# A change to a kernel

A Trainium2 kernel in raw Bass. Each change is traced through the code before it is run; then its result is given, and at the end why.

## The inputs

From the reference program:

~~~python
kernel_name = 'mk_sandwich_d2_jaxref_r8_55eb37'
~~~

The reference program's inputs, by name, type and shape:

~~~text
L0_attn_x: float32 [2, 1024, 256]
L0_attn_wq: float32 [256, 256]
L0_attn_wk: float32 [256, 64]
L0_attn_wv: float32 [256, 64]
L0_attn_wo: float32 [256, 256]
L0_ffn_W_fc: float32 [1024, 256]
L0_ffn_W_proj: float32 [256, 1024]
L1_attn_W_in: float32 [256, 1216]
L1_attn_W_out: float32 [512, 256]
L1_attn_dt_bias: float32 [64]
L1_attn_A_log: float32 [64]
L1_attn_D_param: float32 [64]
L1_attn_B_bias: float32 [64, 64]
L1_attn_C_bias: float32 [64, 64]
L1_attn_rope_freqs: float32 [64, 32]
L1_attn_norm_w: float32 [512]
L1_ffn_factors: float32 [8, 256, 256]
L1_ffn_bias: float32 [256]
~~~

## The kernel

This version passes the check below. Parts that the changes do not touch are left out, as marked.

~~~python
from contextlib import ExitStack
import numpy as np
import concourse.bass as bass
from concourse import mybir
F32 = mybir.dt.float32
BF16 = mybir.dt.bfloat16
I32 = mybir.dt.int32
ALU = mybir.AluOpType
ACT = mybir.ActivationFunctionType
AX = mybir.AxisListType.X
P = 128
BLOCKS = 4
ARENA = 39168
C = 256
KC = C // P
EPS_LN = 1e-5
H0, G0, D0, WIN = 16, 4, 16, 32
HPG = H0 // G0
SPLIT = 6 * D0
NEG = -1e30
QX_BANKS = ((0, 1, 2), (3, 6, 7))
MAX_BANKS = (0, 1, 5)
EPS_FF = float(np.finfo(np.float32).eps)
HID, GROUP = 1024, 64
HK = HID // P
HEADS, HD, NS = 64, 8, 64
DI = HEADS * HD
ROT = NS // 2
EPS_SS = 1e-6
Q = 64
PAIRS = HEADS // 2
ROUND = 1.5 * 2.0 ** 23
RANK = 8
def attention_plan(NT):
    def pieces(i):
        n = i + 1
        if n <= 4:
            nh = 4 // n
            return [(h, nh, 0, n) for h in range(0, H0, nh)]
        nh = 4 // (n - 4)
        return [p for h in range(0, H0, nh) for p in [(q, 1, 0, 4) for q in range(h, h + nh)] + [(h, nh, 4, n - 4)]]
# ... lines 42 to 69 left out
    def __init__(self, region):
        self.region, self.used = region, 0
    def take(self, *shape, dt=F32, parts=P):
        n = int(np.prod(shape))
        words = n if dt == F32 else (n + 1) // 2
        flat = self.region[0:parts, self.used:self.used + words]
        self.used += words
        if dt != F32:
            flat = flat.bitcast(dt)
        assert self.used <= self.region.shape[1], self.used
        if len(shape) == 1:
            return flat
        names = "abcdef"[:len(shape)]
        return flat.rearrange(f"p ({' '.join(names)}) -> p {' '.join(names)}", **dict(zip(names, shape)))
def build(nc, x, wq, wk, wv, wo, w_fc, w_proj, w_in, w_out, dt_bias, a_log, d_param, b_bias, c_bias, freqs, norm_w,
          factors, bias, ident_d, cos_d, sin_d, masks_d, reset_d, pick_d, spread_d, steps_d, heads_d, out):
    NB, T, _ = x.shape
    NT = T // P
# ... lines 88 to 91 left out
    with ctx:
        def sb(name, shape, dt=F32):
            return ctx.enter_context(nc.sbuf_tensor(name, shape, dt))
        def sem(name):
            return ctx.enter_context(nc.semaphore(name))
        PS = ctx.enter_context(nc.psum_tensor("PS", [P, 8, 512], F32))
        def psb(bank, n=1):
            return PS[:, bank, :].bitcast(BF16)
# ... lines 100 to 113 left out
        dpar = sb("dpar", [P, HEADS])
# ... lines 115 to 118 left out
        X = sb("X", [P, NT, C])
        S = sb("S", [P, NT, C])
        XN = S
        XT = sb("XT", [P, KC, T])
# ... lines 123 to 134 left out
        arena = Arena(region)
        def sb(name, shape, dt=F32):
            return arena.take(*shape[1:], dt=dt, parts=shape[0])
        QT = sb("QT", [SPLIT + 3, H0, T], BF16)
        KT = sb("KT", [SPLIT + 3, G0, T], BF16)
        V = sb("V", [P, NT, G0, 32])
        VW = sb("VW", [P, NT, G0, 32])
        QK = sb("QK", [P, 2, 20, D0])
        RA = sb("RA", [P, 20, D0])
        RB = sb("RB", [P, 20, D0])
# ... lines 145 to 147 left out
        QX = sb("QX", [P, 2, 20, 6, D0], BF16)
        MB = sb("MB", [P, H0, 2])
        NM = sb("NM", [P, H0])
        NR = sb("NR", [P, H0])
        MX = sb("MX", [P, 3, H0], BF16)
        MS = sb("MS", [3 * H0, P], BF16)
        ML = sb("ML", [P, H0])
        PL = sb("PL", [P, H0 * WIN])
        PLE = sb("PLE", [P, H0 * WIN])
        PLT = sb("PLT", [P, H0 * WIN])
        PB = sb("PB", [P, 2 * G0, 512])
        OG = sb("OG", [P, 512])
        OL2 = sb("OL2", [P, 2, 512])
        RG = sb("RG", [P, 2, H0])
        AG = sb("AG", [P, C])
        AL = sb("AL", [P, C])
        AG2 = sb("AG2", [P, C])
        ATT = sb("ATT", [P, KC, P])
        attention_used = arena.used
        arena = Arena(region)
        hT = arena.take(HK, T)
        HQ = arena.take(HK, 512)
        RL = arena.take(2, 512)
        YF = arena.take(KC, 512)
        w1T = arena.take(KC, HID)
        w2T = arena.take(HK, C)
        w1T_d = nc.dram_tensor("w1T_scratch", (P, KC * HID), F32, kind="Internal").ap()
        w2T_d = nc.dram_tensor("w2T_scratch", (P, HK * C), F32, kind="Internal").ap()
        arena = Arena(region)
        fac = arena.take(KC, RANK, C)
        onesc = sbl("onesc", [P, 1])
# ... lines 179 to 181 left out
        TW = arena.take(2, 2048)
        TWB = arena.take(2, 2048, dt=BF16)
        TR = arena.take(2, 2048, dt=BF16)
        TA = arena.take(2, 2048)
        TG = arena.take(2, 32)
        TGB = arena.take(2, 32, dt=BF16)
        TH = arena.take(2, 2, 32)
# ... lines 189 to 191 left out
        FR = arena.take(2, ROT, parts=PAIRS)
        FP = arena.take(3, 2, ROT, dt=BF16, parts=PAIRS)
        alog = arena.take(1)
        masks_f = arena.take(2 * P + H0 * WIN)
        arena.used = max(arena.used, attention_used)
        TWT = arena.take(2, 2048)
        steps_f = TWT[0:112, 0, 0:T]
        heads_f = TWT[:, 1, 0:4 * P]
        FE = arena.take(3, 8, P, dt=BF16, parts=PAIRS)
        ones_b = arena.take(T, dt=BF16)
        setup_used = arena.used
        arena = Arena(region)
        XS = arena.take(NT, DI)
        XV = arena.take(4, T)
        DT8 = arena.take(NT, HEADS)
        DTW = arena.take(NT, HEADS)
        ELT = arena.take(NT, HEADS)
        CD = arena.take(PAIRS, T // Q)
        MV = arena.take(PAIRS // 4, T, dt=BF16)
        shared = arena.used
        BCD = arena.take(NT, 3 * NS)
        BSQ = arena.take(NT, 2 * NS)
        DTA = arena.take(NT, HEADS)
        DTE = arena.take(NT, HEADS)
        WT = arena.take(NT, HEADS)
        BD = arena.take(NT, 4, P)
        DT = arena.take(NT, 2, HEADS)
        CUM = arena.take(T)
        LH = arena.take(T)
        LRES = arena.take(T)
        LP = arena.take(3, T, dt=BF16)
        ELH = arena.take(T)
        WH = arena.take(T)
        LCH = arena.take(PAIRS, T // Q)
        RST = arena.take(T)
        prep_used = arena.used
        arena.used = shared
        ZB = arena.take(T)
# ... lines 230 to 235 left out
        BT = arena.take(2, NT, P)
        DD = arena.take(2, T)
        SS = arena.take(2, 16, 16)
        YT = arena.take(NT, 4, HD)
        YC = arena.take(2, 512)
        MT = S[:].rearrange("p t c -> p (t c)").rearrange("p (r t) -> p r t", r=2)
        arena.used = max(arena.used, setup_used, prep_used)
        DEC = arena.take(2, 16, 16)
        UI = arena.take(4, 2, 2, HD, NT)
        US = arena.take(2, NT, 2, 2, HD, 2)
        NL = arena.take(HEADS, Q, dt=BF16)
        steps = arena.take(T, dt=BF16)
        FZ = arena.take(PAIRS, P, dt=BF16)
        heads = arena.take(4, P, dt=BF16)
        arena.used = shared
        SZ = arena.take(2, DI)
        GT = arena.take(2, DI // P, P)
        GQ = arena.take(DI)
        parts_d = nc.dram_tensor("parts_scratch", (P, 4, T), BF16, kind="Internal").ap()
        turns_d = nc.dram_tensor("turns_scratch", (PAIRS, 3, 8, P), BF16, kind="Internal").ap()
        s_w = sem("weights_loaded")
        s_wt = sem("ff_weights_staged")
        s_wb = sem("bf16_identity_ready")
# ... lines 259 to 323 left out
        s_dt = sem("dt_ready")
        s_dtt = sem("dt_transposed")
        s_dtc = sem("dt_t_ready")
        s_rst = sem("reset_loaded")
        s_lh = sem("decays_ready")
        s_lp = sem("parts_ready")
        s_lc = sem("chunk_decays_masked")
        s_eh = sem("decay_exps_ready")
        s_tk = sem("decays_transposed")
        s_tkc = sem("decays_by_token_ready")
# ... lines 334 to 340 left out
        s_nl = sem("decay_weights_loaded")
        s_mv0 = sem("first_rows_loaded")
        s_mv = sem("rows_loaded")
        s_prep = sem("token_factors_ready")
# ... lines 345 to 355 left out
        s_u = sem("inputs_ready")
        s_zc = sem("chunk_sums_ready")
# ... lines 358 to 362 left out
        s_yt = sem("pair_out_t_ready")
# ... lines 364 to 374 left out
        NLOAD = 22
        NCONST = 2
        LAST = PAIRS // 4 - 1
        def at(b, n, back=0):
            return b * PAIRS + (max(n - back, -1) + 1 if isinstance(n, int) else n - back + 1)
        @block.sync
        def _(sp):
# ... lines 382 to 410 left out
            for k in range(4):
                for q in range(3):
                    r = 32 * q + 8 * k
                    sp.dma_start(FZ[r:r + 8].rearrange("r (i k) c -> r k i c", k=4)[:, k], rates[k, q]).then_inc(s_fz, 16)
            sp.dma_start(parts_d[:, 3, :], ones_b).then_inc(s_fz, 16)
            with sp.Fori(0, NB) as b:
                sp.wait_ge(s_out, b * 16)
                sp.dma_start(X[:], x[bass.ds(b, 1), :, :].rearrange("o (t p) c -> p (o t) c", p=P)).then_inc(s_x, 16)
                for i in range(NT):
                    sp.wait_ge(s_ms, b * NT + i + 1)
# ... lines 421 to 427 left out
                sp.wait_ge(s_s, b * BLOCKS * NT + 2 * NT)
                sp.dma_start(RST, reset_d).then_inc(s_rst, 16)
                sp.wait_ge(s_lp, b + 1)
                sp.dma_start(parts_d[:, 0:3, :], LP).then_inc(s_lps, 16)
                sp.wait_ge(s_lps, (b + 1) * 16)
                sp.wait_ge(s_fz, 13 * 16)
                cum = parts_d[0:HEADS].rearrange("(i q) a t -> (q a) i t", q=8)
                low = parts_d[HEADS:].rearrange("(i q) a t -> (q a) i t", q=8)
                for lo, hi, done in ((0, 1, s_mv0), (1, PAIRS // 4, s_mv)):
                    for q in range(3):
                        sp.dma_start(MV[32 * q:32 * q + 32, lo:hi], cum[:, lo:hi]).then_inc(done, 16)
                    sp.dma_start(MV[96:128, lo:hi], low[:, lo:hi]).then_inc(done, 16)
                    if lo == 0:
                        for a in range(3):
                            sp.dma_start(NL[64 + 16 * a:80 + 16 * a], parts_d[HEADS:, a].rearrange("h (k s) -> k h s", s=Q)
                                         ).then_inc(s_nl, 16)
                def swap(n, k):
                    sp.wait_ge(s_t1, at(b, n))
                    for q in range(4):
                        sp.dma_start(T2[32 * q:32 * q + 32, k % 2, :],
                                     T1[32 * (q ^ 1):32 * (q ^ 1) + 32, k % 2, :]).then_inc(s_t2[k % 2], 16)
                swap(0, 0)
                swap(1, 1)
                def slots(it, last):
                    for k in range(4):
                        if not (last and k >= 2):
                            swap(it * 4 + k + 2, k)
# ... lines 455 to 458 left out
                sp.wait_ge(s_res, b + 1)
                sp.dma_start(out[bass.ds(b, 1), :, :].rearrange("o (t p) c -> p (o t) c", p=P), X[:]).then_inc(s_out, 16)
            sp.wait_ge(s_out, 16 * NB)
        @block.gpsimd
        def _(pool):
# ... lines 464 to 504 left out
            with pool.Fori(0, NB) as b:
# ... lines 506 to 532 left out
                        nc.gpsimd.tensor_tensor(HQ[:, 0], HQ[:, 0], HQ[:, k], ALU.add)
                        pool.drain()
                    pool.drain().then_inc(s_hs, 1)
                def slots(it):
                    for k in range(4):
                        n, r = it * 4 + k, k % 2
                        pool.wait_ge(s_pm, at(b, n))
                        nc.gpsimd.tensor_tensor(PB1[:, r], PB1[:, r], PB2, ALU.add).then_inc(s_bb, 1)
                        nc.gpsimd.tensor_tensor(PC1[:, r], PC1[:, r], PC2, ALU.add).then_inc(s_bc, 1)
                slots(0)
                with pool.Fori(1, LAST) as it:
# ... lines 544 to 546 left out
        def _(act):
            def transposed_input(b, block):
                for i in range(NT):
                    act.wait_ge(s_xtp, b * BLOCKS * NT + block * NT + i + 1)
                    nc.scalar.copy(XT[:, :, i * P:(i + 1) * P],
                                   PS[:, 6 + i % 2, 0:KC * P].rearrange("p (k t) -> p k t", k=KC)).then_inc(s_xt, 1)
            act.wait_ge(s_w, 16 * NLOAD)
            nc.scalar.copy(identb[:], ident[:])
            nc.scalar.copy(masks[:], masks_f).then_inc(s_wb, 1)
            nc.scalar.activation(rate[64:128], alog[64:128], ACT.Exp)
            act.drain()
            nc.scalar.mul(rate[64:128], rate[64:128], -1.0).then_inc(s_na, 1)
            act.wait_ge(s_ex, 2)
            nc.scalar.copy(rows[:], PS[:, 4, 0:4 * PAIRS].rearrange("p (k r) -> p k r", k=4)).then_inc(s_rp, 1)
            for u in range(8):
                act.wait_ge(s_wtp, u + 1)
                nc.scalar.copy(TWT[:, u // 4, (u % 4) * 512:(u % 4 + 1) * 512], PS[:, u % 4, :]).then_inc(s_wtc, 1)
            act.wait_ge(s_wtc, 8)
            act.dma_start(w1T_d, TWT[:, 0]).then_inc(s_wts, 16)
# ... lines 566 to 570 left out
            with act.Fori(0, NB) as b:
# ... lines 572 to 633 left out
                for half in range(2):
# ... lines 635 to 645 left out
                    for c in range(KC):
                        act.wait_ge(s_yf, b * 4 + half * 2 + c + 1)
                        act.wait_ge(s_y, b * 4 + half * 2)
                        nc.scalar.copy(YF[:, c], PS[:, 5 + c, :]).then_inc(s_yfc, 1)
                    for j in range(2):
                        act.wait_ge(s_y, b * 4 + half * 2 + j + 1)
                        i = half * 4 + 2 * j
                        nc.scalar.copy(S[:, i:i + 2, :].rearrange("p t c -> p (t c)"), PS[:, (7, 5)[j], :]).then_inc(s_s, 2)
                transposed_input(b, 2)
                for i in range(NT):
                    act.wait_ge(s_in, b * NT + i + 1)
                    nc.scalar.copy(XS[:, i, :], PS[:, i % 2, :])
                    nc.scalar.copy(BCD[:, i, :], PS[:, 2 + i % 2, 0:3 * NS]).then_inc(s_inc, 1)
                act.wait_ge(s_ab, b + 1)
                nc.scalar.activation(DTE, DTA, ACT.Abs)
                act.drain()
                nc.scalar.activation(DTE, DTE, ACT.Exp, scale=-1.0)
                act.drain()
                nc.scalar.activation(DTE, DTE, ACT.Ln, bias=1.0).then_inc(s_lg, 1)
                act.wait_ge(s_lh, b + 1)
                nc.scalar.activation(ELH[64:128], LH[64:128], ACT.Exp)
                nc.scalar.activation(WH[64:128], WH[64:128], ACT.Exp).then_inc(s_eh, 1)
                act.wait_ge(s_tk, b + 1)
                nc.scalar.copy(ELT, PS[:, 1, :].rearrange("p (t h) -> p t h", t=NT))
                nc.scalar.activation(CD, PS[:, 3, :].rearrange("p (r k) -> p r k", r=PAIRS), ACT.Exp)
                nc.scalar.copy(WT, PS[:, 2, :].rearrange("p (t h) -> p t h", t=NT)).then_inc(s_tkc, 1)
                for i in range(NT):
                    act.wait_ge(s_bdt, b * NT + i + 1)
                    nc.scalar.copy(XV[:, :, i * P:(i + 1) * P],
                                   PS[:, 6 + i % 2, :].rearrange("p (k t) -> p k t", k=4)).then_inc(s_xv, 1)
                def whole_turns(n, k):
                    act.wait_ge(s_zm, at(b, n))
                    act.wait_ge(s_pm, at(b, n, 2))
                    nc.scalar.activation(T1[:, k % 2], PS[:, 0:2, :].rearrange("p k t -> p (k t)"), ACT.Identity,
                                         bias=roundc[:], scale=1.0).then_inc(s_tr, 1)
                def sines(n, k):
                    act.wait_ge(s_zw, at(b, n))
                    nc.scalar.activation(T1[:, k % 2], ZB, ACT.Sin, scale=-6.283185).then_inc(s_t1, 1)
                def spread_decays(n, k):
                    act.wait_ge(s_ss, at(b, n, 2))
                    nc.scalar.copy(DEC[:, k % 2, :, 1:16],
                                   CD[:, bass.ds(n, 1), 0:15].to_broadcast([P, 16, 15])).then_inc(s_d0, 1)
                def turn_copy(n, k, half):
                    act.wait_ge(s_tb, at(b, n, 1) * 2 + 1 + half)
                    act.wait_ge(s_zc, at(b, n, 2))
                    nc.scalar.copy(BT[:, k % 2, 4 * half:4 * half + 4].rearrange("p t n -> p (t n)"),
                                   PS[:, 4, :]).then_inc(s_btc, 1)
                def decays(n, k):
                    act.wait_ge(s_dp, at(b, n))
                    act.wait_ge(s_mt, at(b, n, 2))
                    nc.scalar.activation(DD[:, k % 2], PS[:, 0:2, :].rearrange("p k t -> p (k t)"),
                                         ACT.Exp).then_inc(s_de, 1)
                def out_copy(n, k):
                    act.wait_ge(s_yt, at(b, n))
                    act.wait_ge(s_yi, at(b, n, 2))
                    nc.scalar.copy(YC[:, k % 2], PS[:, 6, :]).then_inc(s_yc, 1)
                def slots(it, first, last):
                    for k in range(4):
                        n = it * 4 + k
                        spread_decays(n, k)
                        if not (last and k >= 2):
                            whole_turns(n + 2, k)
                        turn_copy(n, k, 0)
                        if not (last and k >= 2):
                            sines(n + 2, k)
                        if not (first and k == 0):
                            out_copy(n - 1, k + 3)
                        decays(n, k)
                        turn_copy(n, k, 1)
                for k in range(2):
                    whole_turns(k, k)
                    sines(k, k)
                slots(0, True, False)
                with act.Fori(1, LAST) as it:
                    slots(it, False, False)
                slots(LAST, False, True)
                out_copy(PAIRS - 1, 1)
                for i in range(NT + 2):
# ... lines 724 to 727 left out
                    if 0 < i <= NT:
                        n = i - 1
                        act.drain()
                        act.wait_ge(s_gg, b * NT + n + 1)
                        nc.scalar.activation(GQ, XS[:, n, :], ACT.Square, accum_out=gs[:, n:n + 1]).then_inc(s_sq, 1)
                        act.wait_ge(s_gt, b * NT + n + 1)
                        act.wait_ge(s_so, b * NT + max(n - 1, 0))
                        nc.scalar.copy(GT[:, n % 2], PS[:, 2 + n % 2, :].rearrange("p (k t) -> p k t", k=4)).then_inc(s_gtc, 1)
                    if i > 1:
                        n = i - 2
                        act.wait_ge(s_so, b * NT + n + 1)
                        nc.scalar.copy(S[:, n, :], PS[:, 4 + n % 2, 0:C]).then_inc(s_s, 1)
                transposed_input(b, 3)
        @block.vector
        def _(dve):
            def moments(src, arrived=None):
                for i in range(NT):
                    if arrived is not None:
                        dve.wait_ge(s_s, arrived + i + 1)
                    nc.vector.bn_stats(bst[:, i, :], src[:, i, :])
                dve.drain()
                for i in range(NT):
                    nc.vector.bn_aggr(mv[:, i, :], bst[:, i, :])
                dve.drain()
            def root(dst, width=NT):
                w = slice(0, width)
                nc.vector.tensor_scalar(seed[:, w], var[:, w].bitcast(I32), 1, None, ALU.logical_shift_right)
                nc.vector.tensor_scalar(nwt[:, 1, w], var[:, w], -0.5, None, ALU.mult)
                dve.drain()
                nc.vector.tensor_scalar(rs0[:, w].bitcast(I32), seed[:, w], -1, 0x5F3759DF, ALU.mult, ALU.add)
                dve.drain()
                for step in range(3):
                    nc.vector.tensor_tensor(nwt[:, 0, w], rs0[:, w], rs0[:, w], ALU.mult)
                    dve.drain()
                    nc.vector.tensor_tensor(nwt[:, 0, w], nwt[:, 0, w], nwt[:, 1, w], ALU.mult)
                    dve.drain()
                    nc.vector.scalar_tensor_tensor(dst[:, w] if step == 2 else rs0[:, w], nwt[:, 0, w], 1.5,
                                                   rs0[:, w], ALU.add, ALU.mult)
                    dve.drain()
            def norm_input():
                moments(X)
                nc.vector.tensor_scalar(var[:, 0:NT], mv[:, :, 1], EPS_LN, None, ALU.add)
                dve.drain()
                root(rstd)
                for i in range(NT):
                    nc.vector.tensor_scalar(XN[:, i, :], X[:, i, :], mv[:, i, 0:1], rstd[:, i:i + 1], ALU.subtract,
                                            ALU.mult).then_inc(s_xn, 1)
# ... lines 775 to 831 left out
            with dve.Fori(0, NB) as b:
# ... lines 833 to 926 left out
                dve.drain()
                nc.vector.tensor_scalar(var[:, 0:2 * NT], var[:, 0:2 * NT], 1.0 / NS, EPS_SS, ALU.mult, ALU.add)
                dve.wait_ge(s_lg, b + 1)
                nc.vector.scalar_tensor_tensor(DT[:, :, 0], DTA, 0.0, DTE, ALU.max, ALU.add)
                nc.vector.scalar_tensor_tensor(DT[:, :, 1], DTA, 0.0, DTE, ALU.max, ALU.add).then_inc(s_dt, 1)
                dve.drain()
                root(rstd, 2 * NT)
                nc.vector.tensor_scalar(DT8, DT[:, :, 0], float(NS) ** -0.5, None, ALU.mult)
                dve.wait_ge(s_dtt, b + 1)
                dve.wait_ge(s_rst, (b + 1) * 16)
                nc.vector.tensor_tensor_scan(CUM, RST, PS[:, 4:6, :].rearrange("p k t -> p (k t)"), 0.0, ALU.mult, ALU.add)
                dve.drain()
                nc.vector.tensor_scalar(LH, CUM, rate[:], None, ALU.mult)
                dve.drain()
                lh = LH[64:128].rearrange("h (k s) -> h k s", s=Q)
                nc.vector.tensor_tensor(WH[64:128].rearrange("h (k s) -> h k s", s=Q),
                                        lh[:, :, Q - 1:Q].to_broadcast([HEADS, T // Q, Q]), lh, ALU.subtract).then_inc(s_lh, 1)
                nc.vector.tensor_copy(LP[:, 0], LH)
                nc.vector.memset(PS[:, 5, :], 0.0)
                dve.drain()
# ... lines 947 to 952 left out
                dve.drain()
                nc.vector.tensor_tensor(LP[:, 2], LRES, LP[:, 1], ALU.subtract).then_inc(s_lp, 1)
                for i in range(NT):
                    for w in range(2):
# ... lines 957 to 963 left out
                        last = nc.vector.tensor_scalar(o[:, :, 1, :], vb, sc, None, ALU.mult)
                    last.then_inc(s_bd, 1)
                dve.wait_ge(s_tkc, b + 1)
                nc.vector.tensor_tensor(DTW, DT8, WT, ALU.mult).then_inc(s_prep, 1)
                def reduce_turns(n, k):
                    dve.wait_ge(s_tr, at(b, n))
                    dve.wait_ge(s_t1, at(b, n, 1))
                    nc.vector.scalar_tensor_tensor(ZB, T1[:, k % 2], ROUND, PS[:, 0:2, :].rearrange("p k t -> p (k t)"),
                                                   ALU.subtract, ALU.subtract).then_inc(s_zw, 1)
                def products(n, k):
                    dve.wait_ge(s_t2[k % 2], b * PAIRS * 32 + (n - k % 2) * 32 + 64)
                    dve.wait_ge(s_g, at(b, n, 2))
                    dve.wait_ge(s_bc, at(b, n, 1))
                    dve.wait_ge(s_yt, at(b, n, 2))
                    g = lambda j: rows[:, j, bass.ds(n, 1)]
                    nc.vector.scalar_tensor_tensor(PB1[:, k % 2], XV[:, 0], g(0), T1[:, k % 2], ALU.add, ALU.mult)
                    nc.vector.scalar_tensor_tensor(PB2, XV[:, 1], g(1), T2[:, k % 2], ALU.add, ALU.mult)
                    nc.vector.scalar_tensor_tensor(PC1[:, k % 2], XV[:, 2], g(2), T1[:, k % 2], ALU.add, ALU.mult)
                    nc.vector.scalar_tensor_tensor(PC2, XV[:, 3], g(3), T2[:, k % 2], ALU.add, ALU.mult).then_inc(s_pm, 1)
                def inputs(n, k):
                    dve.wait_ge(s_zc, at(b, n, 3))
                    dve.wait_ge(s_yt, at(b, n, 3))
                    m = k // 2 % 2
                    x = XS[:, :, bass.ds(n * 16, 32)]
                    each = x.rearrange("p t (r h d) -> p t r h d", r=2, h=2)
                    all4 = x.rearrange("p t (e d) -> p t e d", d=HD)
                    for c in range(2):
                        for h in range(2):
                            q, t = slice(64 * c, 64 * c + 64), slice(64 * h, 64 * h + 64)
                            f = DT8[q, :, bass.ds(n * 2, 4)].rearrange("p t (r h) -> p t r h", h=2)[:, :, :, h]
                            nc.vector.tensor_tensor(UI[t, 2 * m:2 * m + 2, c, h].rearrange("p r d t -> p t r d"),
                                                    each[q, :, :, h], f.unsqueeze(3).to_broadcast([64, NT, 2, HD]), ALU.mult)
                    for c in range(2):
                        q = slice(64 * c, 64 * c + 64)
                        nc.vector.tensor_tensor(US[q, m, :, :, :, :, c].rearrange("p t r h d -> p t (r h) d"), all4[q],
                                                DTW[q, :, bass.ds(n * 2, 4)].unsqueeze(3).to_broadcast([64, NT, 4, HD]), ALU.mult)
                    dve.drain()
                    d = dpar[:, bass.ds(n * 2, 4)].unsqueeze(1).unsqueeze(3).to_broadcast([P, NT, 4, HD])
                    nc.vector.tensor_tensor(all4, all4, d, ALU.mult).then_inc(s_u, 2)
                def mixing(n, k):
                    dve.wait_ge(s_g, at(b, n))
                    dve.wait_ge(s_de, at(b, n))
                    dve.wait_ge(s_yt, at(b, n, 2))
                    nc.vector.tensor_tensor(MT[:, k % 2].rearrange("p (k t) -> p k t", k=2), PS[:, 2:4, :],
                                            DD[:, k % 2].rearrange("p (k t) -> p k t", k=2), ALU.mult).then_inc(s_mt, 1)
                    dve.wait_ge(s_zc, at(b, n))
                    dve.wait_ge(s_d0, at(b, n))
                    nc.vector.tensor_tensor_scan(SS[:, k % 2].rearrange("p e k -> p (e k)"),
                                                 DEC[:, k % 2].rearrange("p e k -> p (e k)"),
                                                 PS[:, 5, 15:271], 0.0, ALU.mult, ALU.add).then_inc(s_ss, 1)
                def pair_outputs(n):
                    dve.wait_ge(s_yi, at(b, n + 1))
                    e = ELT[:, :, bass.ds(n * 2, 4)].unsqueeze(3).to_broadcast([P, NT, 4, HD])
                    y = PS[:, 7, :].rearrange("p (y t e d) -> p y t e d", y=2, t=NT, d=HD)
                    nc.vector.tensor_tensor(YT, y[:, 0], e, ALU.mult)
                    dve.drain()
                    nc.vector.tensor_tensor(YT, YT, y[:, 1], ALU.add)
                    dve.drain()
                    own = XS[:, :, bass.ds(n * 16, 32)].rearrange("p t (e d) -> p t e d", d=HD)
                    nc.vector.tensor_tensor(own, own, YT, ALU.add).then_inc(s_yd, 2)
                def slots(it, first, last):
                    for k in range(4):
                        n = it * 4 + k
                        products(n, k)
                        if not (first and k == 0):
                            mixing(n - 1, k + 3)
                        if not (last and k >= 2):
                            reduce_turns(n + 2, k)
                        if k % 2 == 1 and not (first and k == 1):
                            pair_outputs(n - 3)
                        if k % 2 == 1 and not (last and k == 3):
                            inputs(n + 1, k + 1)
                reduce_turns(0, 0)
                reduce_turns(1, 1)
                inputs(0, 0)
                slots(0, True, False)
                with dve.Fori(1, LAST) as it:
                    slots(it, False, False)
# ... lines 1042 to 1044 left out
                for i in range(NT):
                    dve.wait_ge(s_sz, b * NT + i + 1)
                    nc.vector.tensor_tensor(XS[:, i, :], XS[:, i, :], SZ[:, i % 2], ALU.mult).then_inc(s_gg, 1)
                dve.wait_ge(s_sq, (b + 1) * NT)
                nc.vector.tensor_scalar(var[:, 0:NT], gs[:], 1.0 / DI, EPS_SS, ALU.mult, ALU.add)
# ... lines 1050 to 1070 left out
        def _(pe):
# ... lines 1072 to 1092 left out
            def transpose_input(b, block):
                for i in range(NT):
                    pe.wait_ge(s_xn, b * BLOCKS * NT + block * NT + i + 1)
                    pe.wait_ge(s_xt, b * BLOCKS * NT + block * NT + max(i - 1, 0))
                    for k in range(KC):
                        last = tr(PS[:, 6 + i % 2, k * P:(k + 1) * P], XN[:, i, k * P:(k + 1) * P], ident[:])
                    last.then_inc(s_xtp, 1)
                pe.wait_ge(s_xt, b * BLOCKS * NT + (block + 1) * NT)
            pe.wait_ge(s_rp, 1)
            pe.wait_ge(s_wtc, 8)
            with pe.Fori(0, NB) as b:
# ... lines 1104 to 1133 left out
                def out_products(n):
                    i, j = units[n * G0][1:3]
                    if j == 0:
                        pe.wait_ge(s_og, b * NT + i)
                    for g in range(G0):
                        v = n * G0 + g
                        pe.wait_ge(s_p, b * nunits + v + 1)
                        mm(PS[32 * g:32 * g + 32, 4, :], V[:, j, g, :], PB[:, v % (2 * G0), :], start=j == 0, stop=j == i,
                           tile_position=(0, 32 * g), skip_group_check=True).then_inc(s_pv, 1)
# ... lines 1143 to 1288 left out
                def phases(it, k):
                    n = it * 4 + k
                    pe.wait_ge(s_de, at(b, n, 3))
                    for half in range(2):
                        last = mm(PS[:, half, :], flat(FZ[0:96, bass.ds(n, 1), :]),
                                  flat(MV[0:96, bass.ds(it, 1), half * 512:(half + 1) * 512]), start=True, stop=True)
                    last.then_inc(s_zm, 1)
                def decay_args(it, k, ahead):
                    n = it * 4 + k
                    if ahead:
                        pe.wait_ge(s_zw, at(b, n + 2))
                    pe.wait_ge(s_de, at(b, n, 1))
                    for half in range(2):
                        t = slice(half * 512, (half + 1) * 512)
                        mm(PS[:, half, :], NL[0:112, bass.ds(n * 2, 2), :].rearrange("r h s -> r (h s)"), steps[0:112, t],
                           start=True, stop=False)
                        last = mm(PS[:, half, :], heads[:, k, :], flat(MV[:, bass.ds(it, 1), t]), start=False, stop=True)
                    last.then_inc(s_dp, 1)
                def turn(n, k, half):
                    r = k % 2
                    if half == 0:
                        pe.wait_ge(s_bb, at(b, n))
                    pe.wait_ge(s_btc, at(b, n, 1) * 2 + half)
                    for i in range(4 * half, 4 * half + 4):
                        last = tr(PS[:, 4, (i % 4) * P:(i % 4 + 1) * P], PB1[:, r, i * P:(i + 1) * P], ident[:])
                    last.then_inc(s_tb, 1)
                def gram(n, k, half):
                    r = k % 2
                    if half == 0:
                        pe.wait_ge(s_w, 16 * NLOAD)
                        pe.wait_ge(s_bc, at(b, n))
                        pe.wait_ge(s_mt, at(b, n, 1))
                    for i in range(4 * half, 4 * half + 4):
                        for h in range(2):
                            for c in range(2):
                                t = slice(i * P + 64 * c, i * P + 64 * c + 64)
                                q = slice(64 * h, 64 * h + 64)
                                last = mm(PS[q, 2 + half, (i % 4) * P + 64 * c:(i % 4) * P + 64 * c + 64],
                                          PB1[q, r, t], PC1[q, r, t], start=True, stop=True, tile_position=(64 * h, 64 * h))
                    if half == 1:
                        last.then_inc(s_g, 1)
                def chunk_sums(n, k):
                    pe.wait_ge(s_btc, at(b, n) * 2)
                    pe.wait_ge(s_u, at(b, n))
                    pe.wait_ge(s_ss, at(b, n, 1))
                    m, r = k // 2 % 2, k % 2
                    for i in range(NT):
                        for h in range(2):
                            w = 2 if i < NT - 1 else 1
                            to = PS[64 * h:64 * h + 64, 5, 16:272].rearrange("p (e k) -> p e k", k=16)
                            last = mm(to[:, 8 * h:8 * h + 8, 2 * i:2 * i + w], BT[:, r, i, 64 * h:64 * h + 64],
                                      US[:, m, i, r, h, :, 0:w], start=True, stop=True, tile_position=(0, 64 * h))
                    last.then_inc(s_zc, 1)
                def outputs(n, k):
                    r, slot = k % 2, k % 4
                    pe.wait_ge(s_ss, at(b, n))
                    pe.wait_ge(s_u, at(b, n))
                    pe.wait_ge(s_yc, at(b, n, 1))
                    states = SS[:, r].rearrange("p e k -> p (e k)").rearrange("p (j k) -> p k j", k=8)
                    each = PC1[:, r].rearrange("p (c k t) -> p k c t", c=2, k=8)
                    for i in range(NT):
                        g, o = i // 2, i % 2 * P
                        mm(PS[32 * g:32 * g + 32, 6, o:o + P].rearrange("p (c t) -> p c t", c=2), states[:, i], each[:, i],
                           start=True, stop=True, tile_position=(0, 32 * g))
                    each = MT[:, r].rearrange("p (c k t) -> p k c t", c=2, k=8)
                    for i in range(NT):
                        g, o = i // 2, i % 2 * P
                        own = UI[:, slot, i % 2].rearrange("p h d t -> p (h d t)").rearrange("p (j t) -> p t j", t=4)
                        last = mm(PS[32 * g:32 * g + 32, 6, 256 + o:256 + o + P].rearrange("p (c t) -> p c t", c=2),
                                  own[:, g], each[:, i], start=True, stop=True, tile_position=(0, 32 * g))
                    last.then_inc(s_yt, 1)
                def turn_outputs(n, k):
                    r = k % 2
# ... lines 1362 to 1372 left out
                def slots(it, first, last_):
                    for k in range(4):
                        n = it * 4 + k
                        turn(n, k, 0)
                        if not (first and k == 0):
                            outputs(n - 1, k + 3)
                        decay_args(it, k, not (last_ and k >= 2))
                        gram(n, k, 0)
                        turn(n, k, 1)
                        gram(n, k, 1)
                        if first and k == 0:
                            pe.wait_ge(s_mv, (b + 1) * 4 * 16)
                        if k == 0:
                            phases(it, 3)
                        elif not last_:
                            phases(it + 1, k - 1)
                        chunk_sums(n, k)
                        if not (first and k == 0):
                            turn_outputs(n - 1, k + 3)
# ... lines 1392 to 1395 left out
                for k in range(3):
                    if k:
                        pe.wait_ge(s_zw, b * PAIRS + k)
                    phases(0, k)
                pe.wait_ge(s_nl, (b + 1) * 3 * 16)
                slots(0, True, False)
                with pe.Fori(1, LAST) as it:
# ... lines 1403 to 1434 left out
def constants(T):
    t = np.arange(T, dtype=np.float32)
    inv_freq = (1.0 / 10000.0 ** (np.arange(0, D0, 2, dtype=np.float32) / D0)).astype(np.float32)
    angles = t[:, None] * np.concatenate([inv_freq, inv_freq])[None, :]
    cos, sin = np.cos(angles).astype(np.float32), np.sin(angles).astype(np.float32)
    sin[:, 0:D0 // 2] *= -1
    by_tile = lambda a: np.ascontiguousarray(a.reshape(T // P, P, D0).transpose(1, 0, 2))
    r = np.arange(P)
    masks = np.concatenate([
        np.where(r[None, :] > r[:, None], NEG, 0.0),
        np.where(r[:, None] > r[None, :], NEG, 0.0),
        np.tile(np.where(np.arange(WIN)[None, :] > (r % WIN)[:, None], NEG, 0.0), (1, H0)),
    ], axis=1).astype(np.float32)
    return dict(
        ident=np.eye(P, dtype=np.float32), cos=by_tile(cos), sin=by_tile(sin), masks=masks,
        reset=np.where((r < HEADS)[:, None], 1.0, np.arange(T)[None, :] % Q != 0).astype(np.float32),
        pick=(r[:, None, None] == 32 * (r[None, None, 0:64] // 16) + 2 * (r[None, None, 0:64] % 16) + r[None, 0:2, None]
              ).astype(np.float32),
        spread=np.concatenate([r[0:HEADS, None] // 2 == r[None, 0:PAIRS], r[0:HEADS, None] % 2 == r[None, :] // 64],
                              axis=1).astype(np.float32),
        steps=np.concatenate([
            np.where(r[0:64, None] > np.arange(T)[None, :] % Q, NEG, 0.0),
            np.where(r[0:48, None] % 16 == np.arange(T)[None, :] // Q, -1.0, 0.0),
        ], axis=0).astype(np.float32),
        heads=np.stack([(r[:, None] >= 96) & ((r[:, None] - 96) // 8 == k) & (r[:, None] % 4 < 3)
                        & (r[:, None] % 8 // 4 == r[None, :] // 64) for k in range(4)], axis=1
                       ).reshape(P, 4 * P).astype(np.float32))
_INS = ["L0_attn_x", "L0_attn_wq", "L0_attn_wk", "L0_attn_wv", "L0_attn_wo", "L0_ffn_W_fc", "L0_ffn_W_proj",
        "L1_attn_W_in", "L1_attn_W_out", "L1_attn_dt_bias", "L1_attn_A_log", "L1_attn_D_param", "L1_attn_B_bias",
        "L1_attn_C_bias", "L1_attn_rope_freqs", "L1_attn_norm_w", "L1_ffn_factors", "L1_ffn_bias"]
_CONSTANTS = ["ident", "cos", "sin", "masks", "reset", "pick", "spread", "steps", "heads"]
def kernel(**inputs):
    import numpy as _np
    import concourse.bacc as _bacc
    from concourse import mybir as _mybir
    from concourse.bass_utils import run_bass_kernel_spmd as _run
    nc = _bacc.Bacc("TRN2", target_bir_lowering=False, num_devices=1)
    made = constants(inputs["L0_attn_x"].shape[1])
    arrays, args = {}, []
    for name in _INS + _CONSTANTS:
        a = _np.ascontiguousarray(inputs[name] if name in _INS else made[name])
        arrays[f"in_{name}_dram"] = a
        args.append(nc.dram_tensor(f"in_{name}_dram", a.shape, _mybir.dt.from_np(a.dtype), kind="ExternalInput").ap())
    shape = inputs["L0_attn_x"].shape
    args.append(nc.dram_tensor("out_0_dram", shape, _mybir.dt.float32, kind="ExternalOutput").ap())
# ... lines 1480 to 1483 left out
~~~

## The check

Each version is built for the chip and then run in the instruction-level simulator with its race detector on. The run must end, and the outputs must be finite and agree with the reference within bounds. A version can fail by a data race, a semaphore race, a deadlock, NaN or inf, wrong values, a read of memory that it has not written, or a refusal by the build. The simulator fills memory that was never written with NaN and refuses most reads of bytes that still belong to an earlier tile.

## Change 1, to the kernel above

~~~diff
--- before.py
+++ after.py
@@ -10,7 +10,7 @@
 AX = mybir.AxisListType.X
 P = 128
 BLOCKS = 4
-ARENA = 39168
+ARENA = 41984
 C = 256
 KC = C // P
 EPS_LN = 1e-5
@@ -203,8 +203,7 @@
         arena = Arena(region)
         XS = arena.take(NT, DI)
         XV = arena.take(4, T)
-        DT8 = arena.take(NT, HEADS)
-        DTW = arena.take(NT, HEADS)
+        XW = arena.take(NT, DI)
         ELT = arena.take(NT, HEADS)
         CD = arena.take(PAIRS, T // Q)
         MV = arena.take(PAIRS // 4, T, dt=BF16)
@@ -218,12 +217,14 @@
         DT = arena.take(NT, 2, HEADS)
         CUM = arena.take(T)
         LH = arena.take(T)
-        LRES = arena.take(T)
+        LRES = BSQ.rearrange("p t n -> p (t n)")
         LP = arena.take(3, T, dt=BF16)
         ELH = arena.take(T)
         WH = arena.take(T)
         LCH = arena.take(PAIRS, T // Q)
-        RST = arena.take(T)
+        LQ = arena.take(3, T, dt=BF16)
+        RST = LQ.rearrange("p q t -> p (q t)").bitcast(F32)[:, 0:T]
+        LN, LS = WH, CUM
         prep_used = arena.used
         arena.used = shared
         ZB = arena.take(T)
@@ -252,6 +253,7 @@
         GT = arena.take(2, DI // P, P)
         GQ = arena.take(DI)
         parts_d = nc.dram_tensor("parts_scratch", (P, 4, T), BF16, kind="Internal").ap()
+        sources_d = nc.dram_tensor("sources_scratch", (HEADS, 3, T), BF16, kind="Internal").ap()
         turns_d = nc.dram_tensor("turns_scratch", (PAIRS, 3, 8, P), BF16, kind="Internal").ap()
         s_w = sem("weights_loaded")
         s_wt = sem("ff_weights_staged")
@@ -327,6 +329,10 @@
         s_rst = sem("reset_loaded")
         s_lh = sem("decays_ready")
         s_lp = sem("parts_ready")
+        s_cum = sem("sums_of_steps_ready")
+        s_ln = sem("log_steps_ready")
+        s_lq = sem("source_parts_ready")
+        s_lqs = sem("source_parts_stored")
         s_lc = sem("chunk_decays_masked")
         s_eh = sem("decay_exps_ready")
         s_tk = sem("decays_transposed")
@@ -437,10 +443,12 @@
                     for q in range(3):
                         sp.dma_start(MV[32 * q:32 * q + 32, lo:hi], cum[:, lo:hi]).then_inc(done, 16)
                     sp.dma_start(MV[96:128, lo:hi], low[:, lo:hi]).then_inc(done, 16)
-                    if lo == 0:
-                        for a in range(3):
-                            sp.dma_start(NL[64 + 16 * a:80 + 16 * a], parts_d[HEADS:, a].rearrange("h (k s) -> k h s", s=Q)
-                                         ).then_inc(s_nl, 16)
+                sp.wait_ge(s_lq, b + 1)
+                sp.dma_start(sources_d, LQ[64:128]).then_inc(s_lqs, 16)
+                sp.wait_ge(s_lqs, (b + 1) * 16)
+                for a in range(3):
+                    sp.dma_start(NL[64 + 16 * a:80 + 16 * a], sources_d[:, a].rearrange("h (k s) -> k h s", s=Q)
+                                 ).then_inc(s_nl, 16)
                 def swap(n, k):
                     sp.wait_ge(s_t1, at(b, n))
                     for q in range(4):
@@ -533,6 +541,14 @@
                         nc.gpsimd.tensor_tensor(HQ[:, 0], HQ[:, 0], HQ[:, k], ALU.add)
                         pool.drain()
                     pool.drain().then_inc(s_hs, 1)
+                pool.wait_ge(s_lh, b + 1)
+                nc.gpsimd.tensor_tensor(LQ[64:128, 0], LS[64:128], onesc[64:128].to_broadcast([HEADS, T]), ALU.mult)
+                pool.drain()
+                nc.gpsimd.tensor_tensor(LS[64:128], LS[64:128], LQ[64:128, 0], ALU.subtract)
+                pool.drain()
+                nc.gpsimd.tensor_copy(LQ[64:128, 1], LS[64:128])
+                pool.drain()
+                nc.gpsimd.tensor_tensor(LQ[64:128, 2], LS[64:128], LQ[64:128, 1], ALU.subtract).then_inc(s_lq, 1)
                 def slots(it):
                     for k in range(4):
                         n, r = it * 4 + k, k % 2
@@ -662,6 +678,9 @@
                 nc.scalar.activation(DTE, DTE, ACT.Exp, scale=-1.0)
                 act.drain()
                 nc.scalar.activation(DTE, DTE, ACT.Ln, bias=1.0).then_inc(s_lg, 1)
+                act.wait_ge(s_cum, b + 1)
+                nc.scalar.activation(LN[64:128], PS[64:128, 4:6, :].rearrange("p k t -> p (k t)"), ACT.Ln,
+                                     scale=float(NS) ** -0.5).then_inc(s_ln, 1)
                 act.wait_ge(s_lh, b + 1)
                 nc.scalar.activation(ELH[64:128], LH[64:128], ACT.Exp)
                 nc.scalar.activation(WH[64:128], WH[64:128], ACT.Exp).then_inc(s_eh, 1)
@@ -699,6 +718,21 @@
                     act.wait_ge(s_yt, at(b, n))
                     act.wait_ge(s_yi, at(b, n, 2))
                     nc.scalar.copy(YC[:, k % 2], PS[:, 6, :]).then_inc(s_yc, 1)
+                def inputs(n, k):
+                    act.wait_ge(s_zc, at(b, n, 3))
+                    act.wait_ge(s_yt, at(b, n, 3))
+                    m = k // 2 % 2
+                    x = XS[:, :, bass.ds(n * 16, 32)].rearrange("p t (r h d) -> p t r h d", r=2, h=2)
+                    for c in range(2):
+                        for h in range(2):
+                            q, t = slice(64 * c, 64 * c + 64), slice(64 * h, 64 * h + 64)
+                            for r in range(2):
+                                nc.scalar.copy(UI[t, 2 * m + r, c, h].rearrange("p d t -> p t d"), x[q, :, r, h])
+                    w = XW[:, :, bass.ds(n * 16, 32)].rearrange("p t (e d) -> p t e d", d=HD)
+                    for c in range(2):
+                        q = slice(64 * c, 64 * c + 64)
+                        last = nc.scalar.copy(US[q, m, :, :, :, :, c].rearrange("p t r h d -> p t (r h) d"), w[q])
+                    last.then_inc(s_u, 2)
                 def slots(it, first, last):
                     for k in range(4):
                         n = it * 4 + k
@@ -712,9 +746,13 @@
                             out_copy(n - 1, k + 3)
                         decays(n, k)
                         turn_copy(n, k, 1)
+                        if k % 2 == 1 and not (last and k == 3):
+                            inputs(n + 1, k + 1)
                 for k in range(2):
                     whole_turns(k, k)
                     sines(k, k)
+                act.wait_ge(s_prep, b + 1)
+                inputs(0, 0)
                 slots(0, True, False)
                 with act.Fori(1, LAST) as it:
                     slots(it, False, False)
@@ -927,20 +965,22 @@
                 dve.drain()
                 nc.vector.tensor_scalar(var[:, 0:2 * NT], var[:, 0:2 * NT], 1.0 / NS, EPS_SS, ALU.mult, ALU.add)
                 dve.wait_ge(s_lg, b + 1)
-                nc.vector.scalar_tensor_tensor(DT[:, :, 0], DTA, 0.0, DTE, ALU.max, ALU.add)
-                nc.vector.scalar_tensor_tensor(DT[:, :, 1], DTA, 0.0, DTE, ALU.max, ALU.add).then_inc(s_dt, 1)
+                nc.vector.scalar_tensor_tensor(DT[:, :, 0], DTA, 1e-30, DTE, ALU.max, ALU.add)
+                nc.vector.scalar_tensor_tensor(DT[:, :, 1], DTA, 1e-30, DTE, ALU.max, ALU.add).then_inc(s_dt, 1)
                 dve.drain()
                 root(rstd, 2 * NT)
-                nc.vector.tensor_scalar(DT8, DT[:, :, 0], float(NS) ** -0.5, None, ALU.mult)
                 dve.wait_ge(s_dtt, b + 1)
                 dve.wait_ge(s_rst, (b + 1) * 16)
-                nc.vector.tensor_tensor_scan(CUM, RST, PS[:, 4:6, :].rearrange("p k t -> p (k t)"), 0.0, ALU.mult, ALU.add)
+                nc.vector.tensor_tensor_scan(CUM, RST, PS[:, 4:6, :].rearrange("p k t -> p (k t)"), 0.0, ALU.mult, ALU.add).then_inc(s_cum, 1)
                 dve.drain()
                 nc.vector.tensor_scalar(LH, CUM, rate[:], None, ALU.mult)
                 dve.drain()
-                lh = LH[64:128].rearrange("h (k s) -> h k s", s=Q)
+                lh, ls = (a[64:128].rearrange("h (k s) -> h k s", s=Q) for a in (LH, LS))
+                dve.wait_ge(s_ln, b + 1)
+                nc.vector.tensor_tensor(LS[64:128], LH[64:128], LN[64:128], ALU.subtract)
+                dve.drain()
                 nc.vector.tensor_tensor(WH[64:128].rearrange("h (k s) -> h k s", s=Q),
-                                        lh[:, :, Q - 1:Q].to_broadcast([HEADS, T // Q, Q]), lh, ALU.subtract).then_inc(s_lh, 1)
+                                        lh[:, :, Q - 1:Q].to_broadcast([HEADS, T // Q, Q]), ls, ALU.subtract).then_inc(s_lh, 1)
                 nc.vector.tensor_copy(LP[:, 0], LH)
                 nc.vector.memset(PS[:, 5, :], 0.0)
                 dve.drain()
@@ -964,7 +1004,9 @@
                         last = nc.vector.tensor_scalar(o[:, :, 1, :], vb, sc, None, ALU.mult)
                     last.then_inc(s_bd, 1)
                 dve.wait_ge(s_tkc, b + 1)
-                nc.vector.tensor_tensor(DTW, DT8, WT, ALU.mult).then_inc(s_prep, 1)
+                nc.vector.tensor_tensor(XW.rearrange("p t (h d) -> p (t h) d", d=HD), XS.rearrange("p t (h d) -> p (t h) d", d=HD),
+                                        WT.rearrange("p t h -> p (t h)").unsqueeze(2).to_broadcast([P, NT * HEADS, HD]),
+                                        ALU.mult).then_inc(s_prep, 1)
                 def reduce_turns(n, k):
                     dve.wait_ge(s_tr, at(b, n))
                     dve.wait_ge(s_t1, at(b, n, 1))
@@ -980,26 +1022,6 @@
                     nc.vector.scalar_tensor_tensor(PB2, XV[:, 1], g(1), T2[:, k % 2], ALU.add, ALU.mult)
                     nc.vector.scalar_tensor_tensor(PC1[:, k % 2], XV[:, 2], g(2), T1[:, k % 2], ALU.add, ALU.mult)
                     nc.vector.scalar_tensor_tensor(PC2, XV[:, 3], g(3), T2[:, k % 2], ALU.add, ALU.mult).then_inc(s_pm, 1)
-                def inputs(n, k):
-                    dve.wait_ge(s_zc, at(b, n, 3))
-                    dve.wait_ge(s_yt, at(b, n, 3))
-                    m = k // 2 % 2
-                    x = XS[:, :, bass.ds(n * 16, 32)]
-                    each = x.rearrange("p t (r h d) -> p t r h d", r=2, h=2)
-                    all4 = x.rearrange("p t (e d) -> p t e d", d=HD)
-                    for c in range(2):
-                        for h in range(2):
-                            q, t = slice(64 * c, 64 * c + 64), slice(64 * h, 64 * h + 64)
-                            f = DT8[q, :, bass.ds(n * 2, 4)].rearrange("p t (r h) -> p t r h", h=2)[:, :, :, h]
-                            nc.vector.tensor_tensor(UI[t, 2 * m:2 * m + 2, c, h].rearrange("p r d t -> p t r d"),
-                                                    each[q, :, :, h], f.unsqueeze(3).to_broadcast([64, NT, 2, HD]), ALU.mult)
-                    for c in range(2):
-                        q = slice(64 * c, 64 * c + 64)
-                        nc.vector.tensor_tensor(US[q, m, :, :, :, :, c].rearrange("p t r h d -> p t (r h) d"), all4[q],
-                                                DTW[q, :, bass.ds(n * 2, 4)].unsqueeze(3).to_broadcast([64, NT, 4, HD]), ALU.mult)
-                    dve.drain()
-                    d = dpar[:, bass.ds(n * 2, 4)].unsqueeze(1).unsqueeze(3).to_broadcast([P, NT, 4, HD])
-                    nc.vector.tensor_tensor(all4, all4, d, ALU.mult).then_inc(s_u, 2)
                 def mixing(n, k):
                     dve.wait_ge(s_g, at(b, n))
                     dve.wait_ge(s_de, at(b, n))
@@ -1015,11 +1037,13 @@
                     dve.wait_ge(s_yi, at(b, n + 1))
                     e = ELT[:, :, bass.ds(n * 2, 4)].unsqueeze(3).to_broadcast([P, NT, 4, HD])
                     y = PS[:, 7, :].rearrange("p (y t e d) -> p y t e d", y=2, t=NT, d=HD)
+                    own = XS[:, :, bass.ds(n * 16, 32)].rearrange("p t (e d) -> p t e d", d=HD)
+                    d = dpar[:, bass.ds(n * 2, 4)].unsqueeze(1).unsqueeze(3).to_broadcast([P, NT, 4, HD])
                     nc.vector.tensor_tensor(YT, y[:, 0], e, ALU.mult)
+                    nc.vector.tensor_tensor(own, own, d, ALU.mult)
                     dve.drain()
                     nc.vector.tensor_tensor(YT, YT, y[:, 1], ALU.add)
                     dve.drain()
-                    own = XS[:, :, bass.ds(n * 16, 32)].rearrange("p t (e d) -> p t e d", d=HD)
                     nc.vector.tensor_tensor(own, own, YT, ALU.add).then_inc(s_yd, 2)
                 def slots(it, first, last):
                     for k in range(4):
@@ -1031,11 +1055,8 @@
                             reduce_turns(n + 2, k)
                         if k % 2 == 1 and not (first and k == 1):
                             pair_outputs(n - 3)
-                        if k % 2 == 1 and not (last and k == 3):
-                            inputs(n + 1, k + 1)
                 reduce_turns(0, 0)
                 reduce_turns(1, 1)
-                inputs(0, 0)
                 slots(0, True, False)
                 with dve.Fori(1, LAST) as it:
                     slots(it, False, False)
@@ -1373,9 +1394,9 @@
                 def slots(it, first, last_):
                     for k in range(4):
                         n = it * 4 + k
-                        turn(n, k, 0)
                         if not (first and k == 0):
                             outputs(n - 1, k + 3)
+                        turn(n, k, 0)
                         decay_args(it, k, not (last_ and k >= 2))
                         gram(n, k, 0)
                         turn(n, k, 1)
@@ -1468,7 +1489,7 @@
     import concourse.bacc as _bacc
     from concourse import mybir as _mybir
     from concourse.bass_utils import run_bass_kernel_spmd as _run
-    nc = _bacc.Bacc("TRN2", target_bir_lowering=False, num_devices=1)
+    nc = _bacc.Bacc("TRN2", target_bir_lowering=False, num_devices=1, dynamic_dma_scratch_size=4096)
     made = constants(inputs["L0_attn_x"].shape[1])
     arrays, args = {}, []
     for name in _INS + _CONSTANTS:
~~~

### Trace

1. Hunks in order.
- `ARENA` 39168 to 41984.
- `DT8`, `DTW` replaced by `XW` (NT×DI).
- `LRES` aliases `BSQ`; new bf16 `LQ`, `RST` aliases it; `LN`=`WH`, `LS`=`CUM`.
- New DRAM `sources_d`; semaphores `s_cum`, `s_ln`, `s_lq`, `s_lqs`.
- SP: `NL` rows 64–111 now come from `sources_d`.
- Pool: splits `LS` into `LQ`.
- ACT: `Ln` of banks 4–5; `inputs` moved here.
- DVE: floor 1e-30, `LS`, `WH`, `XW`; `dpar` scaling moves to `pair_outputs`.
- PE: `outputs(n-1)` before `turn(n,0)`.
- DMA scratch 4096.

2. Does the arena fit? T=1024, NT=8 (`ELT` fills 512 columns). Old: shared 14336 + prep 17408 + tail 7424 = 39168, the old constant. New: shared 17408 words, prep 16896, so `prep_used`=34304. The printed loop buffers take 6912 words. Lines 230–235 are left out, but their use gives `T1`,`T2`,`PB1`,`PC1` 2048 each and `PB2`,`PC2` 1024 each, 10240 in all. 17408+17152+7424 = 41984, equal to the new constant. The arena grows 11264 B; a 16 KiB scratch cut to 4096 B frees 12288 B. How the builder treats that argument is not printed.

3. Offsets from `shared`. Prep: `BSQ` 1536–2560, `WT` 3584–4096, `CUM` 9216–10240, `WH` 13824–14848, `LQ` 15360–16896. Loop: `ZB` 0–1024, unseen block 1024–11264, `DD` 13312–15360, `SS`/`YT`/`YC` 15360–17152.

4. Can a loop buffer overwrite `LS` or `LQ` while Pool or the DMA uses them? SP runs `wait_ge(s_lq, b+1)` and `wait_ge(s_lqs, (b+1)*16)` before `swap(0,0)`. `products(0)` waits on `s_t2`, so DVE's writes to `PB*`, `PC*`, `SS`, `YT`, and everything downstream of them, follow. `T1` is written earlier by `whole_turns(0)`; the order inside the unseen block is not printed, so whether `T1` meets `CUM` cannot be read. `ZB` does not overlap.

5. `RST` inside `LQ`. `RST` is words 0–1024 of 1536. The scan reads it and increments `s_cum`; ACT then gives `s_ln`, DVE gives `s_lh`, and Pool waits `s_lh` before writing `LQ[64:128,0]`. For b=1 the reload comes after SP's own wait `s_lqs`≥16 and `s_out`≥16. Only rows 64–127 go to `sources_d`, and all three parts of them are written by Pool.

6. `LRES` on `BSQ`. 8×128 = 1024 words matches T. The printed ACT preparation does not name `BSQ`; `var` is already reduced at the `1.0 / NS` line, with drains before `LRES` is written. Its last printed read carries `s_lp`, which gates the `MV` loads that `phases` reads. Lines 947–952 and 957–963 are left out.

7. PSUM banks 4–5. ACT waits `s_cum`, attached to the scan itself, so the two reads do not overlap; the Trainium skill, PSUM — Partial Sum Buffer, counts read against read as a collision. DVE's `memset(PS[:, 5, :])` stands behind `dve.wait_ge(s_ln, b + 1)`. PE's next printed writes there, `turn` and `chunk_sums`, need `s_bb` and `s_u`, far later.

8. `LN`/`LS` on DVE. `LH = CUM*rate`, drain, wait `s_ln`, `LS = LH - LN` overwrites `CUM`, drain, then `WH` overwrites `LN`. Each reuse has a drain. The inputs of the `LS` and `WH` subtractions all start at partition 64. ACT's in-place `Exp` on `WH` waits `s_lh`. Pool drains between its four steps and stays on the same partitions in SBUF. The write of `onesc` lies in left-out lines.

9. Values. `steps` carries −1 for the `NL` rows, so `DD = exp(LH_t − LS_s) = exp(LH_t − LH_s)·dt_s/8`: the factor `DT8` that `UI` loses. `WH = exp(lh_last − ls)` makes `WT` equal the old `DTW`, so `XW = XS·WT` equals the old `US` source. `DT[:,:,1]` duplicates dt, so rows 64–127 hold it. dt ≥ 1e-30, so `Ln` is finite; masked entries give exp(−1e30)=0. `sources_d[:, a]` has the (h, k·64+s) form of the old slice. `own*d + YT` is the old sum.

10. ACT `inputs`. Shapes: `UI[t,2m+r,c,h]` as p t d is [64,8,8], as is `x[q,:,r,h]`; the `US` view and `w[q]` are [64,8,4,8]. `XW` is covered by `act.wait_ge(s_prep, b + 1)`. Reuse, b=0: `inputs(2)` m=1 waits for 0; `inputs(4)` m=0 waits `s_zc`,`s_yt`≥2, pairs 0 and 1 done; `inputs(30)` waits ≥28. `s_u` steps 2,4,…,32 per batch, against waits n+1. Register use of ten dynamic slices per call cannot be read off.

11. ACT reads `XS` columns that DVE rewrites. `pair_outputs(0)` waits `s_yi`≥2. That comes from `turn_outputs(1)` (partly left out), behind `outputs(1)` on PE, which waits `s_u`≥2. `s_u` rides on the last of ten ACT copies, and the Trainium skill, PSUM — Partial Sum Buffer, calls that queue strict FIFO. The same chain starts at `s_prep`, so it also puts the `XW` read of `XS` first. Inside, `own*d` is drained before `own+YT`.

12. What left DVE with `inputs`: waits `s_zc`, `s_yt` at n−3 and one drain. `products` and `mixing` hold their own waits (`s_bc`, `s_yt`, `s_zc`). The drain also separated the last `YT` read from the next `YT` write. That read increments `s_yd`; no printed line waits on it, so its waiter is left out and this point rests on unseen code.

13. Deadlock after the PE swap? Slot 1: `outputs(0)` needs `s_ss`≥1, from `mixing(0)` after `products(1)`. Those need `s_t2[1]`≥64 (prologue `sines(1)`, SP swap), `s_bc`≥1, `s_g`,`s_de`,`s_zc`,`s_d0`≥1, all from slot 0. None needs `turn(1,0)`. Slot 15: `outputs(14)` needs `s_yc`≥14 from ACT slot 14 and `s_u`≥15 from ACT slot 13. ACT `inputs(16)` needs `s_yt`,`s_zc`≥14 from PE slots 14 and 13. Slot 31 skips `inputs`; `s_u`=32 came in slot 29. In the prologue `s_lq` depends on `s_lh` only, and `s_prep` precedes `s_zw`. There is no cycle. Banks 6 and 4 keep `s_yc` and `s_btc`.

14. Semaphores. The four new ones increment once per batch, from one producer, with waits at b+1 or (b+1)·16. `s_nl` is still waited at the full 48 per batch. The rewrite of `sources_d` at b=1 follows `s_out`≥16, downstream of PE's `s_nl` wait.

15. Weighing. No printed line gives a certain fault. Open points: ACT registers or the scratch argument (H), and the unseen place of `T1` and waiter of `s_yd` (B). The riskiest new access is Pool and the DMA working in `LS`/`LQ` under the loop buffers, closed by `sp.wait_ge(s_lqs, (b + 1) * 16)` ahead of `swap(0, 0)`. The version is expected to pass.

Verdict before the run: it passes the check (chance of passing: 66 in 100).

### Result

The version passed the check.

## Why change 1 passed

A near version failed with a data race:

~~~text
PsumBankConflict: PSUM bank conflict (core 0): DVE READ(PS) and the earlier Activation READ(PS) both use PSUM bank 4, partitions 64-95, and nothing orders them: the earlier instruction is Activation instruction #373 and engine DVE is only synchronized with Activation instructions through #372.
Prior Instruction I-1991 : ACT Activation wait:S[dt_transposed]>=R[Activation_tmp_719] out=[dt.float32@region_set+2718208:[[41984, 64], [1, 1024]]] in=[dt.float32@PS_set+264192:[[4096, 64], [1, 1024]], 0, 0.125, 0] func=ActivationFunctionType.Ln  update:S[log_steps_ready]++1
[cut]
~~~

From that version to this one:

~~~diff
--- before.py
+++ after.py
@@ -330,4 +330,5 @@
         s_lh = sem("decays_ready")
         s_lp = sem("parts_ready")
+        s_cum = sem("sums_of_steps_ready")
         s_ln = sem("log_steps_ready")
         s_lq = sem("source_parts_ready")
@@ -678,5 +679,5 @@
                 act.drain()
                 nc.scalar.activation(DTE, DTE, ACT.Ln, bias=1.0).then_inc(s_lg, 1)
-                act.wait_ge(s_dtt, b + 1)
+                act.wait_ge(s_cum, b + 1)
                 nc.scalar.activation(LN[64:128], PS[64:128, 4:6, :].rearrange("p k t -> p (k t)"), ACT.Ln,
                                      scale=float(NS) ** -0.5).then_inc(s_ln, 1)
@@ -971,5 +972,5 @@
                 dve.wait_ge(s_dtt, b + 1)
                 dve.wait_ge(s_rst, (b + 1) * 16)
-                nc.vector.tensor_tensor_scan(CUM, RST, PS[:, 4:6, :].rearrange("p k t -> p (k t)"), 0.0, ALU.mult, ALU.add)
+                nc.vector.tensor_tensor_scan(CUM, RST, PS[:, 4:6, :].rearrange("p k t -> p (k t)"), 0.0, ALU.mult, ALU.add).then_inc(s_cum, 1)
                 dve.drain()
                 nc.vector.tensor_scalar(LH, CUM, rate[:], None, ALU.mult)
~~~

The most fragile place is the new ScalarE `Ln`, which reads PSUM banks 4–5 on partitions 64–127. The DVE `tensor_tensor_scan` reads the same banks; in the old printed code it was their sole reader at that point.

The deciding rule comes from the Trainium skill, PSUM — Partial Sum Buffer: two engines on one bank × quadrant collide even when both read, and colliding readers mostly get wrong data. The message applies the same rule.

In the near version both engines waited for `s_dtt` at b+1, so the PE's signal released them together and no semaphore ordered one behind the other. The message names the ACT side: `I-1991`, `Ln`, waiting on `dt_transposed`, scale 0.125 = 64^-0.5. Its input offset 264192 = 64·4096 + 2048 is partition 64, bank 4. Its output offset 2718208 = 64·41984 + 31232, and 31232 = 17408 + 13824 is `WH`, alias `LN`. The DVE instruction is cut off, but the message has DVE synchronized with ACT only up to the instruction before `Ln`, which places it between `dve.wait_ge(s_lg, b + 1)` and `dve.wait_ge(s_ln, b + 1)`; the scan is the only DVE read of `PS` in those lines.

Here the scan carries `.then_inc(s_cum, 1)` and ACT runs `act.wait_ge(s_cum, b + 1)`, so `Ln` starts after the scan completes. The later `memset(PS[:, 5, :], 0.0)` stands behind `dve.wait_ge(s_ln, b + 1)`. On the chip: not run.

The trace in hindsight. Step 7 decided it: `s_cum` on the scan orders the two PSUM reads. Step 15 ranked `LS`/`LQ` riskiest; the near version broke at banks 4–5 instead.



Recounted: 17408 + 17152 + 7424 = 41984; the message's 31232 matches step 3's `WH` offset of 13824.

Resting on left-out lines: step 2 (10240 words inferred), 4 (place of `T1`), 6 (`BSQ` readers), 8 (`onesc`), 11 (`turn_outputs`), 12 (waiter of `s_yd`).

The result settles the scratch argument and ACT registers, since the build accepted them. The race detector reported neither the `T1` nor the `YT` doubt; that holds for the simulator, chip not run.

To carry over. When a change adds a second engine reading a PSUM bank × quadrant that another engine already reads, check that a semaphore orders the two readers against each other. A shared wait on the producer releases both at once.
